# Weight-row broadcast through split bf16 parts, butterfly stages of three vector instructions, rearranged start-up work, and a wider bound for skipping the row maximum

A Trainium2 kernel in raw Bass, reviewed for correctness before it was run.

## The reference

~~~python
import numpy as np
import jax
import jax.numpy as jnp
def _softmax(x, axis=-1):
    return jax.nn.softmax(x, axis=axis)
def _gelu(x):
    return jax.nn.gelu(x, approximate=True)
def _silu(x):
    return jax.nn.silu(x)
def _sigmoid(x):
    return jax.nn.sigmoid(x)
def _layernorm(x, axis=-1, eps=1e-05):
    m = jnp.mean(x, axis=axis, keepdims=True)
    v = jnp.var(x, axis=axis, keepdims=True)
    return (x - m) / jnp.sqrt(v + eps)
def _scatter_add(tgt, idx, src, axis=0):
    return tgt.at[idx].add(src)
def _segment_sum(src, seg, n):
    return jax.ops.segment_sum(src, seg, n)
kernel_name = 'mk_macaron_d1_jaxref_r8_fe181d'
def setup_inputs(seed: int=0):
    np.random.seed(seed)
    _w = jnp.asarray
    def _L0_attn_setup():
        import jax, jax.numpy as jnp
        import numpy as np
        NUM_HEADS = 16
        PHI = 1.6180339887
        STRIDE = 4
        LOCAL = 8
        def _strided_allowed(S):
            i = jnp.arange(S)[:, None]
            j = jnp.arange(S)[None, :]
            return (j % STRIDE == 0) | (jnp.abs(i - j) <= LOCAL)
        key = jax.random.key(seed)
        ks = jax.random.split(key, 6)
        B, S, H = (2, 256, 128)
        scale = H ** (-0.5)
        x = jax.random.normal(ks[0], (B, S, H), jnp.float32)
        q_w = jax.random.normal(ks[1], (H, H), jnp.float32) * scale
        k_w = jax.random.normal(ks[2], (H, H), jnp.float32) * scale
        v_w = jax.random.normal(ks[3], (H, H), jnp.float32) * scale
        o_w = jax.random.normal(ks[4], (H, H), jnp.float32) * scale
        o_b = jax.random.normal(ks[5], (H,), jnp.float32) * 0.01
        unity_scale = jnp.asarray(PHI, jnp.float32)
        return {'x': x, 'q_w': q_w, 'k_w': k_w, 'v_w': v_w, 'o_w': o_w, 'o_b': o_b, 'unity_scale': unity_scale}
    _L0_attn_in = _L0_attn_setup()
    def _L0_ffn_setup():
        import jax, jax.numpy as jnp
        import numpy as np
        D_MODEL = 128
        EXPANSION = 4
        D_HIDDEN = D_MODEL * EXPANSION
        NUM_STAGES = int(np.log2(D_HIDDEN))
        def butterfly(y, weights, dim):
            lead = y.shape[:-1]
            for stage in range(weights.shape[0]):
                s = 2 ** stage
                nb = dim // (2 * s)
                yr = y.reshape(*lead, nb, 2, s)
                a = yr[..., 0, :]
                b = yr[..., 1, :]
                w = weights[stage].reshape(nb, s, 2, 2)
                na = w[..., 0, 0] * a + w[..., 0, 1] * b
                nb2 = w[..., 1, 0] * a + w[..., 1, 1] * b
                y = jnp.stack([na, nb2], axis=-2).reshape(*lead, dim)
            return y
        key = jax.random.key(seed)
        ks = jax.random.split(key, 6)
        B, S = (4, 256)
        x = jax.random.normal(ks[0], (B, S, D_MODEL), jnp.float32)
        W_exp = jax.random.normal(ks[1], (D_MODEL, D_HIDDEN), jnp.float32) * 0.02
        b_exp = jnp.zeros((D_HIDDEN,), jnp.float32)
        up_weights = jax.random.normal(ks[2], (NUM_STAGES, D_HIDDEN // 2, 2, 2), jnp.float32) * 0.02
        up_bias = jnp.zeros((D_HIDDEN,), jnp.float32)
        down_weights = jax.random.normal(ks[3], (NUM_STAGES, D_HIDDEN // 2, 2, 2), jnp.float32) * 0.02
        W_con = jax.random.normal(ks[4], (D_HIDDEN, D_MODEL), jnp.float32) * 0.02
        b_con = jnp.zeros((D_MODEL,), jnp.float32)
        down_bias = jnp.zeros((D_MODEL,), jnp.float32)
        return dict(x=x, W_exp=W_exp, b_exp=b_exp, up_weights=up_weights, up_bias=up_bias, down_weights=down_weights, W_con=W_con, b_con=b_con, down_bias=down_bias)
    _L0_ffn_in = _L0_ffn_setup()
    _d = {'L0_attn_x': _L0_attn_in['x'], 'L0_attn_q_w': _L0_attn_in['q_w'], 'L0_attn_k_w': _L0_attn_in['k_w'], 'L0_attn_v_w': _L0_attn_in['v_w'], 'L0_attn_o_w': _L0_attn_in['o_w'], 'L0_attn_o_b': _L0_attn_in['o_b'], 'L0_attn_unity_scale': _L0_attn_in['unity_scale'], 'L0_ffn_W_exp': _L0_ffn_in['W_exp'], 'L0_ffn_b_exp': _L0_ffn_in['b_exp'], 'L0_ffn_up_weights': _L0_ffn_in['up_weights'], 'L0_ffn_up_bias': _L0_ffn_in['up_bias'], 'L0_ffn_down_weights': _L0_ffn_in['down_weights'], 'L0_ffn_W_con': _L0_ffn_in['W_con'], 'L0_ffn_b_con': _L0_ffn_in['b_con'], 'L0_ffn_down_bias': _L0_ffn_in['down_bias']}
    _x0 = _d['L0_attn_x']
    _d['L0_attn_x'] = jax.random.normal(jax.random.fold_in(jax.random.key(seed), 1), (1, 2048, 128), dtype=_x0.dtype)
    del _x0
    return _d
def reference(L0_attn_x, L0_attn_q_w, L0_attn_k_w, L0_attn_v_w, L0_attn_o_w, L0_attn_o_b, L0_attn_unity_scale, L0_ffn_W_exp, L0_ffn_b_exp, L0_ffn_up_weights, L0_ffn_up_bias, L0_ffn_down_weights, L0_ffn_W_con, L0_ffn_b_con, L0_ffn_down_bias):
    def _L0_attn_ref(x, q_w, k_w, v_w, o_w, o_b, unity_scale):
        import jax, jax.numpy as jnp
        import numpy as np
        NUM_HEADS = 16
        PHI = 1.6180339887
        STRIDE = 4
        LOCAL = 8
        def _strided_allowed(S):
            i = jnp.arange(S)[:, None]
            j = jnp.arange(S)[None, :]
            return (j % STRIDE == 0) | (jnp.abs(i - j) <= LOCAL)
        B, S, H = x.shape
        NH = NUM_HEADS
        D = H // NH
        q = (x @ q_w).reshape(B, S, NH, D).transpose(0, 2, 1, 3)
        k = (x @ k_w).reshape(B, S, NH, D).transpose(0, 2, 1, 3)
        v = (x @ v_w).reshape(B, S, NH, D).transpose(0, 2, 1, 3)
        q = q * jax.nn.sigmoid(unity_scale)
        scores = jnp.einsum('bhqd,bhkd->bhqk', q, k) / jnp.sqrt(jnp.asarray(D, x.dtype))
        allowed = _strided_allowed(S)
        scores = jnp.where(allowed, scores, -jnp.inf)
        attn = jax.nn.softmax(scores, axis=-1)
        out = jnp.einsum('bhqk,bhkd->bhqd', attn, v)
        out = out.transpose(0, 2, 1, 3).reshape(B, S, H)
        return out @ o_w + o_b
    def _L0_ffn_ref(x, W_exp, b_exp, up_weights, up_bias, down_weights, W_con, b_con, down_bias):
        import jax, jax.numpy as jnp
        import numpy as np
        D_MODEL = 128
        EXPANSION = 4
        D_HIDDEN = D_MODEL * EXPANSION
        NUM_STAGES = int(np.log2(D_HIDDEN))
        def butterfly(y, weights, dim):
            lead = y.shape[:-1]
            for stage in range(weights.shape[0]):
                s = 2 ** stage
                nb = dim // (2 * s)
                yr = y.reshape(*lead, nb, 2, s)
                a = yr[..., 0, :]
                b = yr[..., 1, :]
                w = weights[stage].reshape(nb, s, 2, 2)
                na = w[..., 0, 0] * a + w[..., 0, 1] * b
                nb2 = w[..., 1, 0] * a + w[..., 1, 1] * b
                y = jnp.stack([na, nb2], axis=-2).reshape(*lead, dim)
            return y
        h = jnp.einsum('bsd,dh->bsh', x, W_exp) + b_exp
        h = butterfly(h, up_weights, D_HIDDEN)
        h = jax.nn.gelu(h + up_bias, approximate=False)
        h = butterfly(h, down_weights, D_HIDDEN)
        y = jnp.einsum('bsh,hd->bsd', h, W_con) + b_con
        return y + down_bias
    x = L0_attn_x
    x = x + 0.5 * _L0_ffn_ref(_layernorm(x, axis=-1), L0_ffn_W_exp, L0_ffn_b_exp, L0_ffn_up_weights, L0_ffn_up_bias, L0_ffn_down_weights, L0_ffn_W_con, L0_ffn_b_con, L0_ffn_down_bias)
    x = x + _L0_attn_ref(_layernorm(x, axis=-1), L0_attn_q_w, L0_attn_k_w, L0_attn_v_w, L0_attn_o_w, L0_attn_o_b, L0_attn_unity_scale)
    x = x + 0.5 * _L0_ffn_ref(_layernorm(x, axis=-1), L0_ffn_W_exp, L0_ffn_b_exp, L0_ffn_up_weights, L0_ffn_up_bias, L0_ffn_down_weights, L0_ffn_W_con, L0_ffn_b_con, L0_ffn_down_bias)
    return x
_drawn_inputs = setup_inputs
def setup_inputs(seed=0):
    import zlib
    import numpy as np
    out = dict(_drawn_inputs(seed))
    spreads = {'L0_ffn_b_exp': (0.0, 0.1),
     'L0_ffn_up_bias': (0.0, 0.1),
     'L0_ffn_b_con': (0.0, 0.1),
     'L0_ffn_down_bias': (0.0, 0.1)}
    factors = {'L0_attn_o_b': 4.896}
    for name, (base, spread) in spreads.items():
        noise = np.random.default_rng([zlib.crc32(name.encode()), seed]).standard_normal(out[name].shape)
        drawn = base * np.exp(spread * noise) if base else spread * noise
        out[name] = jnp.asarray(drawn.astype(out[name].dtype))
    for name, factor in factors.items():
        out[name] = (out[name] * factor).astype(out[name].dtype)
    return out
~~~

## The kernel before

This version passed the check below.

Parts that the change does not touch are left out, as marked.

~~~python
from contextlib import ExitStack
import numpy as np
import concourse.bass as bass
from concourse import mybir
F32 = mybir.dt.float32
BF16 = mybir.dt.bfloat16
ACT = mybir.ActivationFunctionType
ALU = mybir.AluOpType
AX = mybir.AxisListType
P = 128
S = 2048
NT = S // P
QB = 512
NB = S // QB
TB = QB // P
HID = 512
NC = HID // P
STAGES = 9
NH = 16
D = 8
G = 4
NG = NH // G
STRIDE = 4
LOCAL = 8
KEYS = S // STRIDE
NCH = KEYS // P
PARTS = 3
PROD = PARTS * PARTS * D
ROWS = PROD + PARTS
W = 64
NW = QB // W
WIN = 3 * (W + 2 * LOCAL) // 4
WSTEP = 3 * W // 4
PADK = 3 * LOCAL // 4
LK = 3 * S // 4 + 2 * PADK
BW = 3 * QB // 4 + 2 * PADK
VC = 32
BIG = -1.0e30
EPS = 1e-5
SAFE = 0.5
SC = 2 * QB
NSTEP = 9
def program(nc, x, q_w, k_w, v_w, o_w, o_b, unity, w_exp, b_exp, up_w, up_b, dn_w, w_con, b_con, dn_b,
            ident, identb, mask_k, mask_q, head_sel, ones_s, ones_l, zeros_q, out):
    x_t = x[0].rearrange("(t p) f -> p t f", p=P)
    out_t = out[0].rearrange("(t p) f -> p t f", p=P)
    ctx = ExitStack()
    with ctx:
        def sb(name, shape, dt=F32):
            return ctx.enter_context(nc.sbuf_tensor(name, shape, dt))
        def sem(name):
            return ctx.enter_context(nc.semaphore(name))
        q_st = nc.dram_tensor("q_parts", [PARTS, PARTS, P, S], BF16, kind="Internal").ap()
        ks_st = nc.dram_tensor("k_strided_parts", [PARTS, PARTS, P, KEYS], BF16, kind="Internal").ap()
        kl_st = nc.dram_tensor("k_local_parts", [PARTS, PARTS, P, LK], BF16, kind="Internal").ap()
        m_st = nc.dram_tensor("neg_max_by_query", [PARTS, NB, NH * TB, P], BF16, kind="Internal").ap()
        v_st = nc.dram_tensor("v_local_by_key", [LK, NH * VC], F32, kind="Internal").ap()
        X = sb("resid", [P, NT, P])
        N_MASKS = 4
        LN_A = 2 * NT + 1
        LN_N = LN_A + 1
        FOLDS = 2 * 5 * STAGES + 1
        XN = sb("xnorm", [P, TB, P])
        XT = sb("xnorm_t", [P, QB])
        GH = sb("gelu_h", [P, NC, QB])
        UPW = sb("up_folded", [P, HID])
        UPT = sb("fold_tmp", [P, 2, HID])
        DNR = sb("down_rows", [P, HID])
        DNW = sb("down_folded", [P, NC, P])
        WCON = sb("w_con_sb", [P, NC, P])
        ARENA = sb("probs_all", [P, 9 * SC])
        WROW = ARENA[0:1, :]
        WBL = GH[0:NC, 0:4, :].rearrange("p c q -> p (c q)")[:, 0:(STAGES - 2) * HID // 2].rearrange(
            "p (s k) -> p s k", s=STAGES - 2)
        BB = sb("bias_blocks", [NC, 3, P])
        BR = sb("bias_row", [1, 3, HID])
        UBR = sb("up_bias_row", [1, HID])
        BUP = sb("bias_up", [P, NC])
        ONE = sb("ones", [1, P])
        YB = sb("ffn_bias", [P, 2, P])
        OBB = sb("o_bias", [P, P])
        STAT = sb("stats", [P, NT, 6])
        MV = sb("mean_var", [P, NT, 2])
        VE = sb("var_eps", [P, NT])
        SD = sb("std", [P, NT])
        RS = sb("rstd", [P, NT])
        ID = sb("ident_sb", [P, P])
        IDB = sb("identb_sb", [P, P], BF16)
        MK = sb("mask_k_sb", [P, QB], BF16)
        MQ = sb("mask_q_sb", [P, NT, WIN], BF16)
        QW = sb("q_w_sb", [P, P])
        KW = sb("k_w_sb", [P, P])
        VW = sb("v_w_sb", [P, P])
        OW = sb("o_w_sb", [P, P])
        UN = sb("unity_sb", [P, 1])
        SG = sb("sigm", [P, 4])
        WROW2 = sb("weight_rows_last", [1, 2, 2 * HID])
        QK = [ARENA[:, o:o + 4 * QB] for o in (0, 4 * QB)]
        QKR = ARENA[:, 8 * QB:12 * QB]
        QKP = ARENA[:, 12 * QB:18 * QB].bitcast(BF16).rearrange("p (i s) -> p i s", i=PARTS)
        QOF, SOF, LOF = 0, 2 * QB, 2 * QB + 2 * P
        VN = sb("v_block", [P, 3, NH, VC])
        VS = sb("v_strided", [P, NCH, NH, VC])
        ZR = sb("zeros", [PADK, NH * VC])
        ZB = sb("zerosb", [P, PADK], BF16)
        XTR = sb("xnorm_t_by_key", [P, QB])
        SQ = sb("squares", [P, 2 * QB], BF16)
        HS = sb("head_sel_sb", [P, NH], BF16)
        NM = sb("norms", [NH, NB, 2])
        NX = sb("norms_max", [NH, 4])
        FLT = sb("bound_row", [1, 4])
        FLAG = sb("bounded", [1, 1], mybir.dt.int32)
        KS = sb("k_strided", [ROWS, NH, KEYS], BF16)
        QS = sb("q_slots", [ROWS, NG, G, QB], BF16)
        KL = sb("k_local", [ROWS, NG, G, BW], BF16)
        VL = sb("v_local", [P, NG, NW, G, VC])
        PE_ = ARENA[:, 0:8 * SC].rearrange("p (a h c q) -> p a h c q", a=2, h=G, c=2)
        PL = ARENA[:, 8 * SC:9 * SC].rearrange("p (h w q) -> p h w q", h=G, w=NW // 2)
        OS = sb("o_sb", [P, QB])
        RD = sb("rden", [P, TB, G])
        CT = sb("ctx_rows", [P, TB, P])
        CTT = sb("ctx_t", [P, QB])
        MXS = sb("max_strided", [P, NH, TB])
        MXL = sb("max_local", [P, NH, TB])
        MX = sb("neg_max", [P, NH, TB])
        MT = sb("neg_max_t", [NH * TB, P])
        MR = sb("neg_max_rest", [NH * TB, P])
        MP = sb("neg_max_parts", [NH * TB, PARTS, P], BF16)
        PS = ctx.enter_context(nc.psum_tensor("ps", [P, 8, 512], F32))
        ld_x = sem("ld_x")
        ld_w = sem("ld_w")
        ld_e = sem("ld_e")
        ld_c = sem("ld_c")
        ld_b = sem("ld_b")
        zero_set = sem("zero_set")
        pads_out = sem("pads_out")
        wbc = sem("wbc")
        fold = sem("fold")
        wct = sem("wct")
        dnt = sem("dnt")
        up_done = sem("up_done")
        dn_done = sem("dn_done")
        bias_fold = sem("bias_fold")
        bias_move = sem("bias_move")
        bias_t = sem("bias_t")
# ... lines 146 to 194 left out
        qtr_part = sem("qtr_part")
        qtr_ready = sem("qtr_ready")
        vl_zero = sem("vl_zero")
        bias_move2 = sem("bias_move2")
        r2_ready = sem("r2_ready")
        UPW2 = UPT[:, 0, :]
        DNF = UPW[:, :]
        def at(eng, per, it, k):
            return per * it + k if isinstance(it, int) else eng.snap(it * per + k)
        def head_rows(t, h, a, n):
            return t[:, :, D * h:D * (h + 1), a:a + n].rearrange("i j d s -> (i j) d s")
        def tripled(ap):
            return ap[:, None, :].to_broadcast([P, PARTS, ap.shape[1]])
        block = ctx.enter_context(nc.Block())
        @block.sync
        def _(sp):
            sp.dma_start(WROW[:, :], up_w.rearrange("s k a b -> (s k a b)")[None, :]).then_inc(ld_w, 16)
            sp.dma_start(UPW[:, :], w_exp).then_inc(ld_e, 16)
            sp.dma_start(X[:, :, :], x_t).then_inc(ld_x, 16)
            sp.dma_start(ID[:, :], ident).then_inc(ld_c, 16)
            sp.dma_start(WCON[:, :, :], w_con.rearrange("(c p) d -> p c d", p=P)).then_inc(ld_c, 16)
            sp.dma_start(QW[:, :], q_w).then_inc(ld_c, 16)
            sp.dma_start(KW[:, :], k_w).then_inc(ld_c, 16)
            sp.dma_start(VW[:, :], v_w).then_inc(ld_c, 16)
            sp.dma_start(OW[:, :], o_w).then_inc(ld_c, 16)
            sp.dma_start(UN[:, :], unity[None, :].partition_broadcast(P).rearrange("p a b -> p (a b)")).then_inc(ld_c, 16)
            sp.dma_start(YB[:, 0, :], b_con.partition_broadcast(P)).then_inc(ld_c, 16)
            sp.dma_start(YB[:, 1, :], dn_b.partition_broadcast(P)).then_inc(ld_c, 16)
            sp.dma_start(OBB[:, :], o_b.partition_broadcast(P)).then_inc(ld_c, 16)
            sp.dma_start(IDB[:, :], identb).then_inc(ld_c, 16)
            sp.dma_start(MK[:, :], mask_k).then_inc(ld_c, 16)
            sp.dma_start(MQ[:, :, :], mask_q).then_inc(ld_c, 16)
            sp.dma_start(HS[:, :], head_sel).then_inc(ld_c, 16)
            sp.dma_start(m_st, zeros_q).then_inc(pads_out, 16)
            sp.dma_start(KS[PROD:ROWS, :, :], ones_s).then_inc(pads_out, 16)
            sp.wait_ge(zero_set, N_MASKS)
            for a in (0, LK - PADK):
                sp.dma_start(kl_st[:, :, :, a:a + PADK].rearrange("i j p k -> p (i j) k"),
                             ZB[:, None, :].to_broadcast([P, PARTS * PARTS, PADK])).then_inc(pads_out, 16)
                sp.dma_start(v_st[a:a + PADK, :], ZR[:, :]).then_inc(pads_out, 16)
            sp.wait_ge(wbc, STAGES)
            sp.wait_ge(ld_w, 16)
            sp.dma_start(WROW[:, :], dn_w.rearrange("s k a b -> (s k a b)")[None, :]).then_inc(ld_w, 16)
            for b in range(NB):
                sp.wait_ge(v_ready, 2 * b + 1)
                sp.dma_start(v_st[PADK + 3 * P * b:PADK + 3 * P * (b + 1), :].rearrange("(t p) c -> p t c", p=P),
                             VN[:, :, :, :].rearrange("p t h c -> p t (h c)")).then_inc(v_out, 16)
                if b % 2:
                    f = b // 2
                    sp.wait_ge(split, 4 * f + 4)
                    for j in range(PARTS):
                        sp.dma_start(ks_st[:, j, :, 2 * P * f:2 * P * (f + 1)].rearrange("i p k -> p i k"),
                                     tripled(QKP[:, j, SOF:LOF])).then_inc(parts_out, 16)
                        sp.dma_start(kl_st[:, j, :, PADK + 6 * P * f:PADK + 6 * P * (f + 1)].rearrange("i p k -> p i k"),
                                     tripled(QKP[:, j, LOF:4 * QB])).then_inc(parts_out, 16)
                    for i in range(PARTS):
                        sp.dma_start(q_st[i, :, :, 2 * QB * f:2 * QB * (f + 1)].rearrange("j p s -> p j s"),
                                     tripled(QKP[:, i, QOF:SOF])).then_inc(parts_out, 16)
# ... lines 253 to 272 left out
            sp.end_ifs()
            sp.wait_ge(vl_zero, 1)
            for it in range(NB):
                for g in range(NG):
# ... lines 277 to 280 left out
                    sp.dma_start(QS[PROD:ROWS, g, :, :],
                                 m_st[:, it, G * g * TB:(G * g + G) * TB, :].rearrange("i (h t) c -> i h (t c)", h=G)
                                 ).then_inc(ld_q[g], 16)
                    sp.dma_start(KL[PROD:ROWS, g, :, :], ones_l[:, hs, it * 3 * P:it * 3 * P + BW]).then_inc(ld_q[g], 16)
                    for w in range(2):
                        k0 = it * 3 * P + w * WSTEP
                        src = bass.AP(v_st.tensor, v_st.offset + k0 * NH * VC + G * g * VC,
                                      [[NH * VC, WIN], [2 * WSTEP * NH * VC, NW // 2], [1, G * VC]])
                        dst = VL[w * W:w * W + WIN, g, w:NW:2, :, :].rearrange("p w h c -> p w (h c)")
                        sp.dma_start(dst, src).then_inc(ld_q[g], 16)
            for b in range(NB):
# ... lines 292 to 294 left out
        @block.gpsimd
        def _(pool):
            for st in range(STAGES - 2):
                pool.dma_start(WBL[:, st, :], up_w[st].rearrange("(c k) a b -> c (k a b)", c=NC)).then_inc(ld_b, 16)
            pool.dma_start(WROW2[:, :, :], up_w[STAGES - 2:STAGES].rearrange("s k a b -> s (k a b)")[None, :, :]).then_inc(ld_b, 16)
            pool.dma_start(BB[:, 0, :], b_exp.rearrange("(c p) -> c p", c=NC)).then_inc(ld_b, 16)
            pool.dma_start(UBR[:, :], up_b[None, :]).then_inc(ld_b, 16)
            pool.memset(ZR[:, :], 0.0).then_inc(zero_set, 1)
            pool.memset(ZB[:, :], 0.0).then_inc(zero_set, 1)
            pool.memset(VN[:, :, :, :], 0.0).then_inc(bias_fold, 1)
            pool.memset(VS[:, :, :, :], 0.0).then_inc(bias_fold, 1)
            pool.wait_ge(bias_fold, 2)
            pool.memset(VN[:, :, :, D:D + 1], 1.0).then_inc(zero_set, 1)
            pool.memset(VS[:, :, :, D:D + 1], 1.0).then_inc(zero_set, 1)
            k = 2
            def stage(w4, y, z, t, s, parts):
                nonlocal k
                n = y.shape[1] // (2 * s)
                yv = y.rearrange("p (n i s) -> p n i s", n=n, i=2)
                zv = z.rearrange("p (n i s) -> p n i s", n=n, i=2)
                tv = t.rearrange("p (n i s) -> p n i s", n=n, i=2)
                wv = w4.rearrange("p (n s) c -> p n c s", n=n)
                for o in range(2):
                    pool.tensor_tensor(zv[:, :, o, :], yv[:, :, o, :], wv[:, :, 3 * o, :], ALU.mult).then_inc(bias_fold, 1)
                    pool.tensor_tensor(tv[:, :, o, :], yv[:, :, 1 - o, :], wv[:, :, 1 + o, :], ALU.mult).then_inc(bias_fold, 1)
                k += 4
                pool.wait_ge(bias_fold, k)
                pool.tensor_tensor(z, z, t, ALU.add).then_inc(bias_fold, 1)
                k += 1
                pool.wait_ge(bias_fold, k)
            pool.wait_ge(ld_b, 16 * (STAGES + 1))
            a, b = 0, 1
            for st in range(STAGES - 2):
                stage(WBL[:, st, :].rearrange("p (k c) -> p k c", c=4), BB[:, a, :], BB[:, b, :], BB[:, 2, :], 2 ** st, NC)
                a, b = b, a
            for c in range(NC):
                pool.dma_start(BR[:, 0, c * P:(c + 1) * P], BB[c:c + 1, a, :]).then_inc(bias_move, 16)
            pool.wait_ge(bias_move, 16 * NC)
            a, b = 0, 1
            for st in range(STAGES - 2, STAGES):
                stage(WROW2[:, st - STAGES + 2, :].rearrange("p (k c) -> p k c", c=4), BR[:, a, :], BR[:, b, :], BR[:, 2, :], 2 ** st, 1)
                a, b = b, a
            assert a == 0
            pool.tensor_tensor(BR[:, 1, :], BR[:, 0, :], UBR[:, :], ALU.add).then_inc(bias_done, 1)
            for b in range(NB):
                f, o = b // 2, b % 2
                pool.wait_ge(qk_ready, 3 * b + 3)
                if b:
                    pool.wait_ge(nm_ps, b)
                q, ks, kl = QK[f][:, QB * o:QB * (o + 1)], QK[f][:, SOF + P * o:SOF + P * (o + 1)], \
                    QK[f][:, LOF + 3 * P * o:LOF + 3 * P * (o + 1)]
                pool.tensor_tensor(SQ[:, 0:QB], q, q, ALU.mult).then_inc(sq_done, 1)
                pool.tensor_tensor(SQ[:, QB:QB + P], ks, ks, ALU.mult).then_inc(sq_done, 1)
                pool.tensor_tensor(SQ[:, QB + P:2 * QB], kl, kl, ALU.mult).then_inc(sq_done, 1)
        @block.tensor
        def _(pe):
            pe.wait_ge(zero_set, N_MASKS)
            pe.wait_ge(one_set, 1)
            for f in range(2):
                pe.wait_ge(ld_w, 16 * (f + 1))
                for i in range(STAGES):
                    st = i if f == 0 else STAGES - 1 - i
                    n = f * STAGES + i
                    if n >= 2:
                        pe.wait_ge(fold, 5 * (n - 1) + (n - 2 >= STAGES))
                    for c in range(2):
                        o = st * 2 * HID + c * HID
                        mm = pe.matmul(PS[:, 2 * (n % 2) + c, :], ONE[:, :], WROW[:, o:o + HID], start=True, stop=True)
                    mm.then_inc(wbc, 1)
                if f == 0:
                    pe.wait_ge(ld_c, 16 * 14)
                    for c in range(NC):
                        mm = pe.transpose(PS[:, 4, c * P:(c + 1) * P], WCON[:, c, :], ID[:, :])
                    mm.then_inc(wct, 1)
            pe.wait_ge(bias_done, 1)
            for c in range(NC):
                mm = pe.matmul(PS[:, 5, c:c + 1], BR[:, 1, c * P:(c + 1) * P], ONE[:, 0:1], start=True, stop=True)
            mm.then_inc(bias_t, 1)
            pe.wait_ge(fold, FOLDS)
            for c in range(NC):
                mm = pe.transpose(PS[:, 6, c * P:(c + 1) * P], DNF[:, c * P:(c + 1) * P], ID[:, :])
            mm.then_inc(dnt, 1)
            def transpose_block(b):
                pe.wait_ge(xn_ready, b + 1)
                if b == 0:
                    pe.wait_ge(dn_done, 1)
                    pe.wait_ge(bias_move2, 1)
                else:
                    pe.wait_ge(xt_ready, b)
                for t in range(TB):
                    mm = pe.transpose(PS[:, 0, t * P:(t + 1) * P], XN[:, t, :], ID[:, :])
                mm.then_inc(xt_ps, 1)
            def ffn(b, ahead):
                pe.wait_ge(xt_ready, b + 1)
                for c in range(NC):
                    if b % NB:
                        pe.wait_ge(g_ready, NC * (b - 1) + c + 1)
                    pe.matmul(PS[:, 1 + c, :], UPW2[:, c * P:(c + 1) * P], XT[:, :], start=True, stop=True).then_inc(h_ps, 1)
                if ahead:
                    transpose_block(b + 1)
# ... lines 395 to 405 left out
            def norm_sums(b):
# ... lines 407 to 409 left out
                for c in range(2):
                    mm = pe.matmul(PS[0:NH, 4 + c, :], HS[:, :], SQ[:, c * QB:(c + 1) * QB], start=True, stop=True)
                mm.then_inc(nm_ps, 1)
            for b in range(NB):
                pe.wait_ge(qx_ready, b + 1)
                if b == 0:
                    pe.wait_ge(y_done, NB)
                else:
                    pe.wait_ge(qt_ready, b)
                for t in range(TB):
# ... lines 420 to 422 left out
                if b:
                    pe.wait_ge(qk_ready, 3 * b)
                    pe.wait_ge(v_ready, 2 * b)
                pe.matmul(PS[:, 1, :], QW[:, :], XT[:, :], start=True, stop=True).then_inc(qkv_ps, 1)
                pe.wait_ge(qtr_ready, b + 1)
                pe.matmul(PS[:, 2, :], KW[:, :], XTR[:, :], start=True, stop=True).then_inc(qkv_ps, 1)
                for t in range(TB):
                    mm = pe.matmul(PS[:, 3, t * P:(t + 1) * P], XTR[:, t * P:(t + 1) * P], VW[:, :], start=True, stop=True)
                mm.then_inc(qkv_ps, 1)
                if b:
# ... lines 433 to 440 left out
            with pe.If(pe.value_load(FLAG[0:1, 0:1], min_val=0, max_val=1) == 0):
                for it in range(NB):
                    pe.wait_ge(ld_mq, 16 * 2 * NH * (it + 1))
                    for t in range(TB):
                        for j in range(NG + 1):
# ... lines 446 to 451 left out
                            if j < NG:
                                for h in range(G):
                                    mm = pe.matmul(PS[:, half + h, :], QS[0:PROD, j, h, t * P:(t + 1) * P],
                                                   KS[0:PROD, G * j + h, :], start=True, stop=True)
                            else:
                                for c in range(2):
# ... lines 458 to 475 left out
            def scores(it, g, s):
# ... lines 477 to 486 left out
                else:
                    for c in range(2):
                        pe.matmul(PS[:, b0 + c, :], IDB[:, :], MK[:, :], start=True, stop=False, skip_group_check=True)
                        for i in range(2):
                            h = 2 * c + i
                            for w in range(NW):
                                p0 = W * (w % 2)
                                c0 = i * QB // 2 + (w // 2) * W
                                mm = pe.matmul(PS[p0:p0 + WIN, b0 + c, c0:c0 + W],
                                               KL[:, g, h, w * WSTEP:w * WSTEP + WIN], QS[:, g, h, w * W:(w + 1) * W],
                                               start=False, stop=(w == NW - 1), skip_group_check=True)
                mm.then_inc(s_ps, 1)
            def values(it, g, pair, c):
# ... lines 500 to 506 left out
                for h in range(G):
                    mm = pe.matmul(PS[VC * h:VC * (h + 1), 6, :], VS[:, 2 * pair + c, G * g + h, :], PE_[:, pair, h, c, :],
                                   start=(pair == 0 and c == 0), stop=False, skip_group_check=True)
                if c == 1:
                    mm.then_inc(pv_half, 1)
            def values_local(it, g):
                n = NG * it + g
                pe.wait_ge(p_ready, NSTEP * n + 9)
                for w in range(NW):
                    for h in range(G):
                        mm = pe.matmul(PS[VC * h:VC * (h + 1), 6, w * W:(w + 1) * W], VL[:, g, w, h, :],
                                       PL[:, h, w // 2, :], start=False, stop=True, skip_group_check=True)
                mm.then_inc(o_ps, 1)
            def turn(it, g):
# ... lines 521 to 527 left out
            for it in range(NB):
# ... lines 529 to 553 left out
                for t in range(TB):
                    mm = pe.matmul(PS[:, 7, t * P:(t + 1) * P], CTT[:, t * P:(t + 1) * P], OW[:, :], start=True, stop=True)
                mm.then_inc(op_ps, 1)
                pe.wait_ge(x2_done, it + 1)
# ... lines 558 to 561 left out
        def _(act):
# ... lines 563 to 578 left out
                        act.wait_ge(bias_move2, 1)
                    act.activation(GH[:, c, :], PS[:, 1 + c, :], ACT.Gelu, bias=BUP[:, c:c + 1]).then_inc(g_ready, 1)
            act.wait_ge(ln_step, LN_A)
            root()
            for b in range(NB):
                ffn(b)
            act.wait_ge(ln_step, LN_N + LN_A)
            root()
            act.wait_ge(sig, 3)
            act.wait_ge(zero_set, N_MASKS)
            for b in range(NB):
                f, o = b // 2, b % 2
                act.wait_ge(qt_ps, b + 1)
                if b:
                    act.wait_ge(qkv_ps, 3 * b)
                act.activation(XT[:, :], PS[:, 0, :], ACT.Copy).then_inc(qt_ready, 1)
                xs = PS[:, 0, :].rearrange("p (a r) -> p a r", r=STRIDE)
                act.activation(XTR[:, 0:P], xs[:, :, 0], ACT.Copy).then_inc(qtr_part, 1)
                act.activation(XTR[:, P:QB].rearrange("p (a r) -> p a r", r=STRIDE - 1), xs[:, :, 1:STRIDE],
# ... lines 598 to 604 left out
                if b:
                    act.wait_ge(v_out, 16 * b)
                act.activation(VN[:, :, :, 0:D], PS[:, 3, P:QB].rearrange("p (t h d) -> p t h d", t=3, d=D),
                               ACT.Copy).then_inc(v_ready, 1)
                act.activation(VS[:, b, :, 0:D], PS[:, 3, 0:P].rearrange("p (h d) -> p h d", d=D),
                               ACT.Copy).then_inc(v_ready, 1)
            for it in range(NB):
                for g in range(NG):
                    u = NG * it + g
                    for s in range(NSTEP):
# ... lines 615 to 617 left out
                        if s < 8:
# ... lines 619 to 621 left out
                            act.activation(PE_[:, pair, h, :, :], PS[:, b0:b0 + 2, :], ACT.Exp).then_inc(p_ready, 1)
                        else:
                            if u:
                                act.wait_ge(o_ps, u)
# ... lines 626 to 632 left out
        def _(dve):
            lnc = [0]
            def ln_link(ins):
                lnc[0] += 1
                ins.then_inc(ln_step, 1)
            def ln_stats():
                for t in range(NT):
                    ln_link(dve.bn_stats(STAT[:, t, :], X[:, t, :]))
# ... lines 641 to 643 left out
                dve.wait_ge(ln_step, lnc[0])
                ln_link(dve.tensor_scalar(VE[:, :], MV[:, :, 1], EPS, None, ALU.add))
                assert lnc[0] % LN_N == LN_A
            def ln_inv(n):
# ... lines 648 to 651 left out
            def normalize(b, done):
                for t in range(TB):
                    i = (b % NB) * TB + t
                    ins = dve.tensor_scalar(XN[:, t, :], X[:, i, :], MV[:, i, 0:1], RS[:, i:i + 1], ALU.subtract, ALU.mult)
                ins.then_inc(done, 1)
            def add_bias(b):
                ts = slice((b % NB) * TB, (b % NB) * TB + TB)
                dve.wait_ge(xn_ready, b + 1)
                bias = YB[:, 0:1, :].to_broadcast([P, TB, P])
                dve.scalar_tensor_tensor(X[:, ts, :], bias, 0.5, X[:, ts, :], ALU.mult, ALU.add).then_inc(r_ready, 1)
            dve.memset(ONE[:, :], 1.0).then_inc(one_set, 1)
            dve.memset(VL[:, :, :, :, :].rearrange("p g w h c -> p (g w h c)"), 0.0).then_inc(vl_zero, 1)
            dve.wait_ge(ld_x, 16)
            ln_stats()
            fc = [0]
            def fold_link(ins):
                fc[0] += 1
                ins.then_inc(fold, 1)
            def stage(n, st, y, z, t, down):
                s = 2 ** st
                m = HID // (2 * s)
                yv, zv, tv = (a.rearrange("p (n i s) -> p n i s", n=m, i=2) for a in (y, z, t))
                b0 = 2 * (n % 2)
                wv = PS[:, b0:b0 + 2, :].rearrange("p a b -> p (a b)").rearrange("p (n s c) -> p n c s", n=m, c=4)
                dve.wait_ge(wbc, n + 1)
                for o in range(2):
                    cross = (2 - o) if down else (1 + o)
                    fold_link(dve.tensor_tensor(zv[:, :, o, :], yv[:, :, o, :], wv[:, :, 3 * o, :], ALU.mult))
                    fold_link(dve.tensor_tensor(tv[:, :, o, :], yv[:, :, 1 - o, :], wv[:, :, cross, :], ALU.mult))
                dve.wait_ge(fold, fc[0])
                fold_link(dve.tensor_tensor(z, z, t, ALU.add))
                dve.wait_ge(fold, fc[0])
            dve.wait_ge(ld_e, 16)
            bufs = [UPW[:, :], UPT[:, 0, :]]
            for i in range(STAGES):
                stage(i, i, bufs[i % 2], bufs[(i + 1) % 2], UPT[:, 1, :], False)
            ln_inv(1)
            normalize(0, xn_ready)
            dve.wait_ge(wct, 1)
            fold_link(dve.tensor_copy(DNR[:, :], PS[:, 4, :]))
            dve.wait_ge(fold, fc[0])
            bufs = [DNR[:, :], UPW[:, :]]
            for i in range(STAGES):
                stage(STAGES + i, STAGES - 1 - i, bufs[i % 2], bufs[(i + 1) % 2], UPT[:, 1, :], True)
            assert fc[0] == FOLDS
            dve.wait_ge(bias_t, 1)
            dve.tensor_copy(BUP[:, :], PS[:, 5, 0:NC]).then_inc(bias_move2, 1)
            dve.wait_ge(dnt, 1)
            dve.tensor_copy(DNW[:, :, :].rearrange("p c d -> p (c d)"), PS[:, 6, :]).then_inc(dn_done, 1)
            dve.wait_ge(sig, 1)
            dve.tensor_scalar(SG[:, 1:2], SG[:, 0:1], float(np.sqrt(D)), float(np.sqrt(D)), ALU.mult, ALU.add).then_inc(sig, 1)
            dve.wait_ge(sig, 2)
            dve.reciprocal(SG[:, 2:3], SG[:, 1:2]).then_inc(sig, 1)
            dve.tensor_tensor(YB[:, 0, :], YB[:, 0, :], YB[:, 1, :], ALU.add).then_inc(r_ready, 1)
            dve.wait_ge(r_ready, 1)
            def ffn(b, ahead):
# ... lines 708 to 714 left out
                dve.scalar_tensor_tensor(X[:, ts, :], PS[:, 5, :].rearrange("p (t d) -> p t d", t=TB), 0.5, X[:, ts, :],
                                         ALU.mult, ALU.add).then_inc(y_done, 1)
            def split_blocks(f):
                dve.wait_ge(qk_ready, 6 * f + 6)
# ... lines 719 to 721 left out
                dve.wait_ge(split, 4 * f + 1)
                dve.tensor_tensor(QKR, QK[f], QKP[:, 0, :], ALU.subtract).then_inc(split, 1)
                dve.wait_ge(split, 4 * f + 2)
                dve.tensor_copy(QKP[:, 1, :], QKR).then_inc(split, 1)
                dve.wait_ge(split, 4 * f + 3)
                dve.tensor_tensor(QKP[:, 2, :], QKR, QKP[:, 1, :], ALU.subtract).then_inc(split, 1)
            def norms(b):
                dve.wait_ge(nm_ps, b + 1)
# ... lines 730 to 732 left out
            dve.wait_ge(y_done, NB)
            ln_stats()
            ln_inv(2)
            for b in range(NB):
                if b:
                    dve.wait_ge(qt_ps, b)
                else:
                    dve.wait_ge(xt_ps, NB)
                normalize(b, qx_ready)
# ... lines 742 to 749 left out
            dve.wait_ge(nm_step, NB + 1)
            dve.tensor_tensor(NX[:, 2:3], NX[:, 0:1], NX[:, 1:2], ALU.mult).then_inc(nm_step, 1)
            dve.wait_ge(bt_ps, 1)
            dve.tensor_reduce(FLT[:, 0:1], PS[0:1, 7, 0:NH], AX.X, ALU.max).then_inc(nm_step, 1)
            dve.wait_ge(nm_step, NB + 3)
            dve.tensor_scalar(FLAG[:, :], FLT[:, 0:1], SAFE * SAFE, None, ALU.is_le).then_inc(flag_set, 1)
            dve.wait_ge(flag_set, 1)
            with dve.If(dve.value_load(FLAG[0:1, 0:1], min_val=0, max_val=1) == 0):
                for it in range(NB):
                    for t in range(TB):
                        for j in range(NG + 1):
# ... lines 761 to 763 left out
                            if j < NG:
                                dve.tensor_reduce(MXS[:, G * j:G * j + G, t], PS[:, half:half + 4, :], AX.X, ALU.max).then_inc(mx_red, 1)
                            else:
                                dve.tensor_reduce(MXL[:, :, t].rearrange("p (c h) -> p c h", c=2),
                                                  PS[:, half:half + 2, 0:8 * WIN].rearrange("p c (h k) -> p c h k", h=8),
# ... lines 769 to 771 left out
                    dve.wait_ge(mx_step, 2 * it + 1)
                    dve.tensor_scalar(MX[:, :, :], MX[:, :, :], -1.0, None, ALU.mult).then_inc(mx_step, 1)
                    dve.wait_ge(mt_ps, it + 1)
                    dve.tensor_copy(MT[:, :], PS[0:NH * TB, 0, 0:P]).then_inc(mt_step, 1)
# ... lines 776 to 779 left out
                    dve.wait_ge(mt_step, 5 * it + 2)
                    dve.tensor_tensor(MR[:, :], MT[:, :], MP[:, 0, :], ALU.subtract).then_inc(mt_step, 1)
                    dve.wait_ge(mt_step, 5 * it + 3)
                    dve.tensor_copy(MP[:, 1, :], MR[:, :]).then_inc(mt_step, 1)
                    dve.wait_ge(mt_step, 5 * it + 4)
                    dve.tensor_tensor(MP[:, 2, :], MR[:, :], MP[:, 1, :], ALU.subtract).then_inc(mt_step, 1)
            dve.end_ifs()
            dve.wait_ge(qx_ready, NB)
            for it in range(NB):
                ts = slice(it * TB, it * TB + TB)
                dve.tensor_tensor(X[:, ts, :], X[:, ts, :], OBB[:, None, :].to_broadcast([P, TB, P]), ALU.add).then_inc(r2_ready, 1)
                for g in range(NG):
                    n = NG * it + g
# ... lines 793 to 802 left out
                    dve.tensor_tensor(CT[:, :, G * D * g:G * D * (g + 1)].rearrange("p t (h d) -> p t h d", h=G),
                                      ov[:, :, :, 0:D], RD[:, :, :, None].to_broadcast([P, TB, G, D]),
                                      ALU.mult).then_inc(o_ctx, 1)
                dve.wait_ge(ct_ps, it + 1)
                dve.tensor_copy(CTT[:, :], PS[:, 7, :]).then_inc(ct_sb, 1)
# ... lines 808 to 811 left out
            dve.wait_ge(x2_done, NB)
            ln_stats()
            ln_inv(3)
            normalize(NB, xn_ready)
            for b in range(NB, 2 * NB):
                ffn(b, b < 2 * NB - 1)
def constants():
    bf = mybir.dt.np(BF16)
    n = np.arange(WIN)
    rel = STRIDE * (n // 3) + n % 3 + 1 - LOCAL
    q = np.arange(W)
    far = np.abs(rel[:, None] - q[None, :]) > LOCAL
    mk = np.full((2, W, W), BIG, np.float32)
    mk[:, :WIN, :] = np.where(far, BIG, 0.0)
    mask_k = np.tile(mk.reshape(P, W), (1, QB // W))
    mq = np.zeros((P, NT, WIN), np.float32)
    for t in range(NT):
        for w in range(2):
            key = t * P + w * W + rel
            shut = far | (key < 0)[:, None] | (key >= S)[:, None]
            mq[w * W:(w + 1) * W, t, :] = np.where(shut, BIG, 0.0).T
    ones_l = np.ones((PARTS, NH, LK), np.float32)
    ones_l[:, :, :PADK] = 0.0
    ones_l[:, :, LK - PADK:] = 0.0
    return {
        "ident": np.eye(P, dtype=np.float32), "identb": np.eye(P).astype(bf),
        "mask_k": mask_k.astype(bf), "mask_q": mq.astype(bf), "head_sel": np.kron(np.eye(NH), np.ones((D, 1))).astype(bf),
        "ones_s": np.ones((PARTS, NH, KEYS)).astype(bf), "ones_l": ones_l.astype(bf),
        "zeros_q": np.zeros((PARTS, NB, NH * TB, P)).astype(bf),
    }
_INS = ["L0_attn_x", "L0_attn_q_w", "L0_attn_k_w", "L0_attn_v_w", "L0_attn_o_w", "L0_attn_o_b", "L0_attn_unity_scale",
        "L0_ffn_W_exp", "L0_ffn_b_exp", "L0_ffn_up_weights", "L0_ffn_up_bias", "L0_ffn_down_weights", "L0_ffn_W_con",
        "L0_ffn_b_con", "L0_ffn_down_bias"]
def kernel(**inputs):
    import concourse.bacc as bacc
    from concourse.bass_utils import run_bass_kernel_spmd as run
    nc = bacc.Bacc("TRN2", target_bir_lowering=False, num_devices=1)
    arrays, args = {}, []
    for name in _INS:
        a = np.ascontiguousarray(inputs[name])
        arrays[name] = a.reshape(a.shape or (1,))
    arrays.update(constants())
    for name, a in arrays.items():
        args.append(nc.dram_tensor(name, a.shape, mybir.dt.from_np(a.dtype), kind="ExternalInput").ap())
    args.append(nc.dram_tensor("out", (1, S, P), F32, kind="ExternalOutput").ap())
    program(nc, *args)
    r = run(nc, [arrays], core_ids=[0])
    return r.results[0]["out"]
~~~

## The change

The change shortens the serial start of the kernel. Butterfly weights are loaded as 18 rows per matrix at three partition blocks, split into three bf16 parts, and broadcast with a selector matmul that sums the parts back to fp32. Each butterfly stage becomes two multiplies and one add through a pair-swapping access pattern. The V and VL clears and the layernorm statistics move off the critical path, and `SAFE` rises to 40 so that attention skips the max pass when the score bound is safe in fp32.

~~~diff
--- before.py
+++ after.py
@@ -36,13 +36,13 @@
 BW = 3 * QB // 4 + 2 * PADK
 VC = 32
 BIG = -1.0e30
 EPS = 1e-5
-SAFE = 0.5
+SAFE = 40.0
 SC = 2 * QB
 NSTEP = 9
 def program(nc, x, q_w, k_w, v_w, o_w, o_b, unity, w_exp, b_exp, up_w, up_b, dn_w, w_con, b_con, dn_b,
-            ident, identb, mask_k, mask_q, head_sel, ones_s, ones_l, zeros_q, out):
+            ident, identb, mask_k, mask_q, head_sel, row_sel, ones_s, ones_l, zeros_q, out):
     x_t = x[0].rearrange("(t p) f -> p t f", p=P)
     out_t = out[0].rearrange("(t p) f -> p t f", p=P)
     ctx = ExitStack()
     with ctx:
@@ -55,12 +55,12 @@
         kl_st = nc.dram_tensor("k_local_parts", [PARTS, PARTS, P, LK], BF16, kind="Internal").ap()
         m_st = nc.dram_tensor("neg_max_by_query", [PARTS, NB, NH * TB, P], BF16, kind="Internal").ap()
         v_st = nc.dram_tensor("v_local_by_key", [LK, NH * VC], F32, kind="Internal").ap()
         X = sb("resid", [P, NT, P])
-        N_MASKS = 4
+        N_MASKS = 2
         LN_A = 2 * NT + 1
         LN_N = LN_A + 1
-        FOLDS = 2 * 5 * STAGES + 1
+        FOLDS = 2 * 3 * STAGES + 1
         XN = sb("xnorm", [P, TB, P])
         XT = sb("xnorm_t", [P, QB])
         GH = sb("gelu_h", [P, NC, QB])
         UPW = sb("up_folded", [P, HID])
@@ -68,9 +68,13 @@
         DNR = sb("down_rows", [P, HID])
         DNW = sb("down_folded", [P, NC, P])
         WCON = sb("w_con_sb", [P, NC, P])
         ARENA = sb("probs_all", [P, 9 * SC])
-        WROW = ARENA[0:1, :]
+        WROW = sb("weight_rows", [32 * PARTS, 2, HID])
+        WRR = sb("weight_rest", [32 * PARTS, HID])
+        WMID = sb("weight_mid", [32 * PARTS, HID], BF16)
+        WPT = sb("weight_parts", [32 * PARTS, 2, HID], BF16)
+        RSEL = sb("row_sel_sb", [32 * PARTS, 2 * STAGES], BF16)
         WBL = GH[0:NC, 0:4, :].rearrange("p c q -> p (c q)")[:, 0:(STAGES - 2) * HID // 2].rearrange(
             "p (s k) -> p s k", s=STAGES - 2)
         BB = sb("bias_blocks", [NC, 3, P])
         BR = sb("bias_row", [1, 3, HID])
@@ -127,9 +131,13 @@
         MR = sb("neg_max_rest", [NH * TB, P])
         MP = sb("neg_max_parts", [NH * TB, PARTS, P], BF16)
         PS = ctx.enter_context(nc.psum_tensor("ps", [P, 8, 512], F32))
         ld_x = sem("ld_x")
-        ld_w = sem("ld_w")
+        ld_w = [sem(f"ld_w{f}") for f in range(2)]
+        w_zero = sem("w_zero")
+        w_split = sem("w_split")
+        v_zero = sem("v_zero")
+        v_ones = sem("v_ones")
         ld_e = sem("ld_e")
         ld_c = sem("ld_c")
         ld_b = sem("ld_b")
         zero_set = sem("zero_set")
@@ -200,17 +208,26 @@
         UPW2 = UPT[:, 0, :]
         DNF = UPW[:, :]
         def at(eng, per, it, k):
             return per * it + k if isinstance(it, int) else eng.snap(it * per + k)
+        def swapped(ap):
+            ps, n, (step, two), s = ap.ap
+            return bass.AP(ap.tensor, ap.offset + step, [ps, n, [-step, two], s])
         def head_rows(t, h, a, n):
             return t[:, :, D * h:D * (h + 1), a:a + n].rearrange("i j d s -> (i j) d s")
         def tripled(ap):
             return ap[:, None, :].to_broadcast([P, PARTS, ap.shape[1]])
         block = ctx.enter_context(nc.Block())
         @block.sync
         def _(sp):
-            sp.dma_start(WROW[:, :], up_w.rearrange("s k a b -> (s k a b)")[None, :]).then_inc(ld_w, 16)
-            sp.dma_start(UPW[:, :], w_exp).then_inc(ld_e, 16)
+            sp.wait_ge(w_zero, 1)
+            for f, w in ((0, up_w), (1, dn_w)):
+                for k in range(PARTS):
+                    sp.dma_start(WROW[32 * k:32 * k + 2 * STAGES, f, :],
+                                 w.rearrange("s (c k) a b -> (s c) (k a b)", c=2)).then_inc(ld_w[f], 16)
+                if f == 0:
+                    sp.dma_start(RSEL[:, :], row_sel).then_inc(ld_w[0], 16)
+                    sp.dma_start(UPW[:, :], w_exp).then_inc(ld_e, 16)
             sp.dma_start(X[:, :, :], x_t).then_inc(ld_x, 16)
             sp.dma_start(ID[:, :], ident).then_inc(ld_c, 16)
             sp.dma_start(WCON[:, :, :], w_con.rearrange("(c p) d -> p c d", p=P)).then_inc(ld_c, 16)
             sp.dma_start(QW[:, :], q_w).then_inc(ld_c, 16)
@@ -231,11 +248,8 @@
             for a in (0, LK - PADK):
                 sp.dma_start(kl_st[:, :, :, a:a + PADK].rearrange("i j p k -> p (i j) k"),
                              ZB[:, None, :].to_broadcast([P, PARTS * PARTS, PADK])).then_inc(pads_out, 16)
                 sp.dma_start(v_st[a:a + PADK, :], ZR[:, :]).then_inc(pads_out, 16)
-            sp.wait_ge(wbc, STAGES)
-            sp.wait_ge(ld_w, 16)
-            sp.dma_start(WROW[:, :], dn_w.rearrange("s k a b -> (s k a b)")[None, :]).then_inc(ld_w, 16)
             for b in range(NB):
                 sp.wait_ge(v_ready, 2 * b + 1)
                 sp.dma_start(v_st[PADK + 3 * P * b:PADK + 3 * P * (b + 1), :].rearrange("(t p) c -> p t c", p=P),
                              VN[:, :, :, :].rearrange("p t h c -> p t (h c)")).then_inc(v_out, 16)
@@ -300,25 +314,19 @@
             pool.dma_start(BB[:, 0, :], b_exp.rearrange("(c p) -> c p", c=NC)).then_inc(ld_b, 16)
             pool.dma_start(UBR[:, :], up_b[None, :]).then_inc(ld_b, 16)
             pool.memset(ZR[:, :], 0.0).then_inc(zero_set, 1)
             pool.memset(ZB[:, :], 0.0).then_inc(zero_set, 1)
-            pool.memset(VN[:, :, :, :], 0.0).then_inc(bias_fold, 1)
-            pool.memset(VS[:, :, :, :], 0.0).then_inc(bias_fold, 1)
-            pool.wait_ge(bias_fold, 2)
-            pool.memset(VN[:, :, :, D:D + 1], 1.0).then_inc(zero_set, 1)
-            pool.memset(VS[:, :, :, D:D + 1], 1.0).then_inc(zero_set, 1)
-            k = 2
+            k = 0
             def stage(w4, y, z, t, s, parts):
                 nonlocal k
                 n = y.shape[1] // (2 * s)
                 yv = y.rearrange("p (n i s) -> p n i s", n=n, i=2)
                 zv = z.rearrange("p (n i s) -> p n i s", n=n, i=2)
                 tv = t.rearrange("p (n i s) -> p n i s", n=n, i=2)
                 wv = w4.rearrange("p (n s) c -> p n c s", n=n)
-                for o in range(2):
-                    pool.tensor_tensor(zv[:, :, o, :], yv[:, :, o, :], wv[:, :, 3 * o, :], ALU.mult).then_inc(bias_fold, 1)
-                    pool.tensor_tensor(tv[:, :, o, :], yv[:, :, 1 - o, :], wv[:, :, 1 + o, :], ALU.mult).then_inc(bias_fold, 1)
-                k += 4
+                pool.tensor_tensor(zv, yv, wv[:, :, 0:4:3, :], ALU.mult).then_inc(bias_fold, 1)
+                pool.tensor_tensor(tv, swapped(yv), wv[:, :, 1:3, :], ALU.mult).then_inc(bias_fold, 1)
+                k += 2
                 pool.wait_ge(bias_fold, k)
                 pool.tensor_tensor(z, z, t, ALU.add).then_inc(bias_fold, 1)
                 k += 1
                 pool.wait_ge(bias_fold, k)
@@ -335,8 +343,13 @@
                 stage(WROW2[:, st - STAGES + 2, :].rearrange("p (k c) -> p k c", c=4), BR[:, a, :], BR[:, b, :], BR[:, 2, :], 2 ** st, 1)
                 a, b = b, a
             assert a == 0
             pool.tensor_tensor(BR[:, 1, :], BR[:, 0, :], UBR[:, :], ALU.add).then_inc(bias_done, 1)
+            pool.memset(VN[:, :, :, :], 0.0).then_inc(v_zero, 1)
+            pool.memset(VS[:, :, :, :], 0.0).then_inc(v_zero, 1)
+            pool.wait_ge(v_zero, 2)
+            pool.memset(VN[:, :, :, D:D + 1], 1.0).then_inc(v_ones, 1)
+            pool.memset(VS[:, :, :, D:D + 1], 1.0).then_inc(v_ones, 1)
             for b in range(NB):
                 f, o = b // 2, b % 2
                 pool.wait_ge(qk_ready, 3 * b + 3)
                 if b:
@@ -347,20 +360,20 @@
                 pool.tensor_tensor(SQ[:, QB:QB + P], ks, ks, ALU.mult).then_inc(sq_done, 1)
                 pool.tensor_tensor(SQ[:, QB + P:2 * QB], kl, kl, ALU.mult).then_inc(sq_done, 1)
         @block.tensor
         def _(pe):
-            pe.wait_ge(zero_set, N_MASKS)
             pe.wait_ge(one_set, 1)
             for f in range(2):
-                pe.wait_ge(ld_w, 16 * (f + 1))
+                pe.wait_ge(w_split, 5 * (f + 1))
                 for i in range(STAGES):
                     st = i if f == 0 else STAGES - 1 - i
                     n = f * STAGES + i
                     if n >= 2:
-                        pe.wait_ge(fold, 5 * (n - 1) + (n - 2 >= STAGES))
+                        pe.wait_ge(fold, 3 * (n - 1) + (n - 2 >= STAGES))
                     for c in range(2):
-                        o = st * 2 * HID + c * HID
-                        mm = pe.matmul(PS[:, 2 * (n % 2) + c, :], ONE[:, :], WROW[:, o:o + HID], start=True, stop=True)
+                        r = 2 * st + c
+                        mm = pe.matmul(PS[:, 2 * (n % 2) + c, :], RSEL[:, r:r + 1].to_broadcast([32 * PARTS, P]),
+                                       WPT[:, f, :], start=True, stop=True)
                     mm.then_inc(wbc, 1)
                 if f == 0:
                     pe.wait_ge(ld_c, 16 * 14)
                     for c in range(NC):
@@ -584,9 +597,9 @@
                 ffn(b)
             act.wait_ge(ln_step, LN_N + LN_A)
             root()
             act.wait_ge(sig, 3)
-            act.wait_ge(zero_set, N_MASKS)
+            act.wait_ge(v_ones, 2)
             for b in range(NB):
                 f, o = b // 2, b % 2
                 act.wait_ge(qt_ps, b + 1)
                 if b:
@@ -658,12 +671,21 @@
                 ts = slice((b % NB) * TB, (b % NB) * TB + TB)
                 dve.wait_ge(xn_ready, b + 1)
                 bias = YB[:, 0:1, :].to_broadcast([P, TB, P])
                 dve.scalar_tensor_tensor(X[:, ts, :], bias, 0.5, X[:, ts, :], ALU.mult, ALU.add).then_inc(r_ready, 1)
+            dve.memset(WROW[:, :, :], 0.0).then_inc(w_zero, 1)
             dve.memset(ONE[:, :], 1.0).then_inc(one_set, 1)
-            dve.memset(VL[:, :, :, :, :].rearrange("p g w h c -> p (g w h c)"), 0.0).then_inc(vl_zero, 1)
-            dve.wait_ge(ld_x, 16)
-            ln_stats()
+            def split_weights(f):
+                dve.wait_ge(ld_w[f], 16 * (PARTS + (f == 0)))
+                dve.tensor_copy(WPT[:, f, :], WROW[:, f, :]).then_inc(w_split, 1)
+                dve.wait_ge(w_split, 5 * f + 1)
+                dve.tensor_tensor(WRR[:, :], WROW[:, f, :], WPT[:, f, :], ALU.subtract).then_inc(w_split, 1)
+                dve.wait_ge(w_split, 5 * f + 2)
+                dve.tensor_copy(WMID[:, :], WRR[:, :]).then_inc(w_split, 1)
+                dve.wait_ge(w_split, 5 * f + 3)
+                dve.tensor_copy(WPT[32:64, f, :], WMID[32:64, :]).then_inc(w_split, 1)
+                dve.tensor_tensor(WPT[64:96, f, :], WRR[64:96, :], WMID[64:96, :], ALU.subtract).then_inc(w_split, 1)
+            split_weights(0)
             fc = [0]
             def fold_link(ins):
                 fc[0] += 1
                 ins.then_inc(fold, 1)
@@ -672,20 +694,22 @@
                 m = HID // (2 * s)
                 yv, zv, tv = (a.rearrange("p (n i s) -> p n i s", n=m, i=2) for a in (y, z, t))
                 b0 = 2 * (n % 2)
                 wv = PS[:, b0:b0 + 2, :].rearrange("p a b -> p (a b)").rearrange("p (n s c) -> p n c s", n=m, c=4)
+                wc = wv[:, :, 1:3, :] if not down else swapped(wv[:, :, 1:3, :])
                 dve.wait_ge(wbc, n + 1)
-                for o in range(2):
-                    cross = (2 - o) if down else (1 + o)
-                    fold_link(dve.tensor_tensor(zv[:, :, o, :], yv[:, :, o, :], wv[:, :, 3 * o, :], ALU.mult))
-                    fold_link(dve.tensor_tensor(tv[:, :, o, :], yv[:, :, 1 - o, :], wv[:, :, cross, :], ALU.mult))
+                fold_link(dve.tensor_tensor(zv, yv, wv[:, :, 0:4:3, :], ALU.mult))
+                fold_link(dve.tensor_tensor(tv, swapped(yv), wc, ALU.mult))
                 dve.wait_ge(fold, fc[0])
                 fold_link(dve.tensor_tensor(z, z, t, ALU.add))
                 dve.wait_ge(fold, fc[0])
             dve.wait_ge(ld_e, 16)
             bufs = [UPW[:, :], UPT[:, 0, :]]
             for i in range(STAGES):
                 stage(i, i, bufs[i % 2], bufs[(i + 1) % 2], UPT[:, 1, :], False)
+            split_weights(1)
+            dve.wait_ge(ld_x, 16)
+            ln_stats()
             ln_inv(1)
             normalize(0, xn_ready)
             dve.wait_ge(wct, 1)
             fold_link(dve.tensor_copy(DNR[:, :], PS[:, 4, :]))
@@ -693,8 +717,9 @@
             bufs = [DNR[:, :], UPW[:, :]]
             for i in range(STAGES):
                 stage(STAGES + i, STAGES - 1 - i, bufs[i % 2], bufs[(i + 1) % 2], UPT[:, 1, :], True)
             assert fc[0] == FOLDS
+            dve.memset(VL[:, :, :, :, :].rearrange("p g w h c -> p (g w h c)"), 0.0).then_inc(vl_zero, 1)
             dve.wait_ge(bias_t, 1)
             dve.tensor_copy(BUP[:, :], PS[:, 5, 0:NC]).then_inc(bias_move2, 1)
             dve.wait_ge(dnt, 1)
             dve.tensor_copy(DNW[:, :, :].rearrange("p c d -> p (c d)"), PS[:, 6, :]).then_inc(dn_done, 1)
@@ -835,8 +860,9 @@
     ones_l[:, :, LK - PADK:] = 0.0
     return {
         "ident": np.eye(P, dtype=np.float32), "identb": np.eye(P).astype(bf),
         "mask_k": mask_k.astype(bf), "mask_q": mq.astype(bf), "head_sel": np.kron(np.eye(NH), np.ones((D, 1))).astype(bf),
+        "row_sel": np.tile(np.eye(32)[:, :2 * STAGES], (PARTS, 1)).astype(bf),
         "ones_s": np.ones((PARTS, NH, KEYS)).astype(bf), "ones_l": ones_l.astype(bf),
         "zeros_q": np.zeros((PARTS, NB, NH * TB, P)).astype(bf),
     }
 _INS = ["L0_attn_x", "L0_attn_q_w", "L0_attn_k_w", "L0_attn_v_w", "L0_attn_o_w", "L0_attn_o_b", "L0_attn_unity_scale",
~~~

## The check

The check is the build for the chip, then a run in the instruction-level simulator with its race detector on. The run must end, and the outputs must be finite and agree with the reference within bounds. The ways it can end:

A. it passes
B. a data race: two accesses to the same memory (SBUF, PSUM or DRAM) that nothing orders, a PSUM bank conflict among them
C. a semaphore race: a wait that different increments can meet, or an increment or clear that is not ordered with a wait and can change what the wait sees
D. deadlock or hang: instructions wait on each other for ever, whether the build finds the cycle, the simulator stops, or the run times out
E. NaN or inf turns up in an output or on the way
F. wrong values: finite, but they differ from the reference by more than the check allows
G. a read of memory that was never written or still holds another tile's data, or an access out of bounds
H. the build refuses the kernel: no space, an operand or instruction that the hardware rules do not allow, or a check of the builder such as low-precision accumulation
I. the chip stops the program with an error

## The review, before the run

**Weight rows.** The DVE memset of `WROW` signals `w_zero`, and SP waits on it before loading.
- The rearrange `"s (c k) a b -> (s c) (k a b)"` with c=2 gives 18 rows of 512, which fits `32 * k:32 * k + 2 * STAGES`.
- `ld_w[0]` reaches 64 (three loads and `RSEL`) and `ld_w[1]` reaches 48. `16 * (PARTS + (f == 0))` asks for exactly these totals.
- Rows 18 to 31 of each block are zero in both `WROW` and `row_sel`, so the K=96 contraction reads no unwritten bytes.

**Split.** There are five `w_split` increments per f, and each dependent read follows a wait.
- At f=1 `WRR` is rewritten after `w_split` >= 6. That covers the last f=0 reader.
- PE waits for 5, then 10. The sixth increment cannot come early, because DVE first needs `wbc` from PE.
- PE reaches `RSEL` through DVE's `ld_w[0]` wait and `w_split`.
- Block 0 holds the high part, block 32 the middle and block 64 the remainder. Their sum restores about 24 bits. Inputs at partitions 32 and 64 start in matching quadrants.

**Fold counts.** Each stage gives 3 increments, so 27 + 1 + 27 = 55 = `FOLDS`.
- PE reuses a bank pair at `3 * (n - 1) + (n - 2 >= STAGES)`, which is stage n-2 complete. For n=10 this is 27; for n=11 it is 31, counting the `DNR` copy.

**Butterfly indices.** `0:4:3` picks columns 0 and 3.
- `swapped` starts one step later and walks back, giving y[1-o].
- The up fold uses columns 1,2. The down fold uses the swapped pair 2,1, matching the old `cross = 2 - o`.
- The negative step stays inside the row: for s=256 it starts at 256 and returns to 0.
- The `CT` multiply is also written with three free dimensions per operand, though its patterns need only two. Only one multiply input is in PSUM.

**Pool.** `k` starts at 0 because the VN and VS memsets left `bias_fold`. The waits are 2, 3, 5, 6 and so on, matching the issues.

**VN, VS, VL.**
- The zero memsets finish at `v_zero` 2, the ones at `v_ones` 2, and ScalarE waits `v_ones` before writing.
- SP reads VN after `v_ready`, which carries the order. PE's dropped `zero_set` wait is replaced by the same chain, since its VS reads follow ScalarE's writes.
- `zero_set` now counts only `ZR` and `ZB`, so `N_MASKS = 2` is right.
- `vl_zero` still guards the VL loads.

**Deadlock.** SP's first wait needs only a DVE memset. Pool's chain to `v_ones` needs only its own DMAs. `split_weights(1)` needs only loads issued at the start.

**Space.** The visible tensors come to about 187 KB per partition before, plus about 9.3 KB, so roughly 196.5 KB. The SBUF page of the Trainium skill gives about 208 KiB usable. `WROW` no longer shares `ARENA`, which removes a hazard.

**Selector matmul.** The stationary operand is a stride-0 column, `RSEL[:, r:r + 1].to_broadcast(...)`, in bf16 like the moving operand. The TensorE page allows column steps from -1,023 to 1,024 for fast weight load, so 0 is in range. The output fills one bank.

**SAFE.** With q scaled by sigmoid(1.618)/sqrt(8), about 0.295, the largest |q||k| should be near 12 to 14.
- At 0.5 the max pass ran. At 40 `FLAG` becomes 1 and the pass is skipped.
- exp(40) is about 2.4e17 and exp(-40) about 4e-18, both comfortable in fp32.
- `m_st` is preset by `zeros_q`, so the extra rows add zero. Masked entries still give exp(-1e30) = 0. Padded keys give exp(0) times a zero V row.
- The visible waits after the `If` do not use `ld_mq`, `mx_red` or `mt_step`.

**Least trusted.** The untaken branch deserves the least trust, because these inputs did not exercise it before and the waits at the head of `scores` are not shown. PE needs the last `v_ready` before overwriting bank 3. The bodies share banks 0 to 7 with the main loop, so that wait most likely sits before the `If`. The hand-built negative-step patterns come second.

Chances: A 76, B 6, C 2, D 4, E 1, F 3, G 2, H 5, I 1.

Forecast: A

## The result

The version passed the check.

## Which parts matter

Each of these was run through the same check:

- the change without its part at lines 211 to 309 (from `sp.dma_start(WROW[:, :], up_w.rearrange("s k a b -> (s k a b)")[None, `) of the kernel before: was refused by the build ("AssertionError: in_.size() = 9216, out.size() = 98304 in_.shape = (1, 9216), out.shape = (96, 2, 512) /   line 885, in kernel: program(nc, *args) /   line 220, in program: @block.sync")

## Why

**Weight rows and their load semaphores.** The clear, the loads and the split of `WROW` are chained. SP starts with `sp.wait_ge(w_zero, 1)`, so no load of `WROW` overlaps the DVE memset. DVE then waits `dve.wait_ge(ld_w[f], 16 * (PARTS + (f == 0)))`, which is 64 for f=0 (three loads and `RSEL`) and 48 for f=1. Each number is everything that semaphore ever receives.

All seven transfers counted by `ld_w` are issued with no wait between the two matrices, so the split into two semaphores matters. The DMA page of the Trainium skill says completion is not in issue order. With one shared `ld_w`, a wait for 64 could be met partly by f=1 loads (not run). The old single semaphore was safe because SP waited for `wbc` and `ld_w` before issuing the second load.

The memset is also needed for values. Each block of 32 partitions is loaded only in 18 rows, and the matmul contracts over all 96. Without the memset, the split would read rows of `WROW` that were never written (not run).

**The split.** The high part is copied to all 96 partitions, the rest is formed from it, and only then are blocks 32 and 64 of `WPT` overwritten. `dve.wait_ge(w_split, 5 * f + 1)` and the waits for `5 * f + 2` and `5 * f + 3` keep that order. PE waits for 5 and 10. The sixth increment cannot precede the fifth, because DVE reaches `split_weights(1)` only after `wbc` 9, and PE gives `wbc` only after `w_split` 5. That chain also protects `WRR` and `WMID` when they are rewritten.

**Stages.** Three increments per stage give 27 + 1 + 27 = 55 = `FOLDS`. PE rewrites a bank pair after `fold` reaches `3 * (n - 1) + (n - 2 >= STAGES)`: 27 at n=10 means stage 8 is complete, and 31 at n=11 means stage 9 is complete, counting the `DNR` copy. Keeping the factor 5 would ask for 10 at n=3, while DVE cannot pass 9 (stages 0 to 2) before it needs that matmul: a deadlock (not run).

**Pair swap.** `swapped` begins one step later and walks back, so it reads y[1-o] without leaving the row. The up fold takes columns 1, 2 and the down fold 2, 1, as the old `cross` did.

**VN and VS.** `pool.wait_ge(v_zero, 2)` orders the zeros before the ones, and `act.wait_ge(v_ones, 2)` orders both before ScalarE's writes. The later readers of VN and VS need ScalarE's result, so they inherit the order. `zero_set` is left with two producers, matching `N_MASKS = 2`.

**SAFE.** The test compares a product of squared norms with 1600. If it holds, no score exceeds 40 in size, up to the bf16 rounding of the squares. exp(40) is about 2.4e17, which fp32 sums hold easily. `m_st` is preset from `zeros_q`, so the maximum rows add zero.

**What the runs settle.** The full change passes. The one partial run put back the old load lines, and with them the old Pool clears of VN and VS and `k = 2`, against the new `WROW`. It was refused by the build at the load, with in `(1, 9216)` and out `(96, 2, 512)`. It shows that the layout and the loads belong together, and nothing about ordering. No run shows which value `FLAG` took, so it is not settled whether the maximum pass was skipped. The left-out waits in `scores` and `values` are also not settled by reading.

## On a chip

The simulator pass does not settle how a chip handles the stride-0 stationary operand in `RSEL[:, r:r + 1].to_broadcast([32 * PARTS, P])`, the negative-step reads built by `swapped` from PSUM and on GpSimd, or the accuracy of its exponential if scores are no longer shifted by a maximum. This rests on the code; no chip run is shown.

## The review in hindsight

The forecast was right. The deciding step was to count every changed semaphore against its waits, among them `ld_w` 64 and 48, `w_split` 5 and 10, `fold` 27 and 31 up to 55, `zero_set` 2. It also traced why the sixth `w_split` increment cannot arrive early. The index check of `swapped` against the old `cross` closed the main wrong-value risk, and the sum of about 196.5 KB closed the space risk.

One statement is firmer than its support: "At 40 `FLAG` becomes 1 and the pass is skipped." That rests on an estimate of 12 to 14 for the largest product of norms, given without a derivation, and no run shows the flag. The kernel before passed with the same branch code at the smaller bound, but that pass covers only the path its flag chose, so the forecast needed the skipped path to be right if `FLAG` changed.

The review counted `ld_w` correctly but did not say why two semaphores are needed once both matrices load without a wait between them. It rightly marked the waits of `scores` as not visible.

## What to carry to other kernels

When loads that used to be separated by a wait are issued together, give each group that is waited for separately its own semaphore, and wait for everything that semaphore will receive. When instructions are fused, recount every wait that used the old number per trip, including offsets such as the one for an extra copy. When a buffer changes its layout, recheck its loads with it; here the build refused the old load of 9216 elements against the new shape of 98304.
